# A change to a kernel

A Trainium2 kernel in raw Bass. Each change is traced through the code before it is run; then its result is given, and at the end why.

## The inputs

From the reference program:

~~~python
kernel_name = 'mk_macaron_d1_jaxref_r8_69cd41'
~~~

The reference program's inputs, by name, type and shape:

~~~text
L0_attn_hidden: float32 [8, 512, 128]
L0_attn_W_ctrl: float32 [128, 864]
L0_attn_b_ctrl: float32 [864]
L0_attn_W_block: float32 [64, 2, 2]
L0_attn_qconv_w: float32 [128, 4]
L0_attn_kconv_w: float32 [128, 4]
L0_attn_vconv_w: float32 [128, 4]
L0_attn_rms_m_w: float32 [8]
L0_attn_rms_v_w: float32 [128]
L0_attn_W_out: float32 [256, 128]
L0_attn_b_out: float32 [128]
L0_ffn_router_w: float32 [8, 128]
L0_ffn_gate_w: float32 [8, 512, 128]
L0_ffn_up_w: float32 [8, 512, 128]
L0_ffn_down_w: float32 [8, 128, 512]
~~~

## The kernel

This version passes the check below. Parts that the changes do not touch are left out, as marked.

~~~python
from contextlib import ExitStack
import numpy as np
import concourse.bass as bass
from concourse import mybir
P = 128
B, S, D = 8, 512, 128
H, HD, KT = 16, 8, 4
E, I = 8, 512
# ... lines 9 to 15 stand in the diff
    [0, D, D // 2, D, D, D, D, H, H, D]).tolist()
PAIR_ROWS = 5
HEAD_ROWS = 3 * HD + 2
FIRST = PAIR_ROWS * NPAIR + D
SECOND = HEAD_ROWS * H
# ... lines 21 to 26 left out
L_WB = L_BANG + 1
L_RMSV = L_WB + 4
L_RMSM = L_RMSV + 2
L_BOG = L_RMSM + HD
# ... lines 31 to 37 stand in the diff
TWO_PI_LO = TWO_PI - TWO_PI_HI
ROUND = 1.5 * 2 ** 23
PI_DOWN = 3.1415925
VEC_DOWN = 2.0 ** -20
VEC_CUT = 1e23
VEC_OVER = 2.0 ** 128 * VEC_DOWN ** 2
SCORE_FLOOR = -87.0
# ... lines 45 to 54 stand in the diff
RING_ROUTER2 = RING_ATT + NB * BLOCK_USES
def over(ap, axis, n):
    a = ap.unsqueeze(axis)
    shape = list(a.shape)
    shape[axis] = n
    return a.broadcast_to(shape)
class Chain:
    def __init__(self, eng, sem):
        self.eng, self.sem, self.base, self.k, self.saved = eng, sem, 0, 0, []
    def link(self, ins):
        ins.then_inc(self.sem, 1)
        self.k += 1
        self.eng.wait_ge(self.sem, self.base + self.k)
    def enter(self, i, per):
        self.saved.append((self.base, self.k))
        self.base, self.k = self.base + self.k + i * per, 0
    def leave(self, rounds, per):
        assert self.k == per, (self.k, per)
        self.base, k = self.saved.pop()
        self.k = k + rounds * per
def macaron_kernel(nc, hidden, w_ctrl, lane_consts, w_mem, w_vec, router_wt, gate_wt, up_wt, down_wt, out):
    ctx = ExitStack()
    with ctx:
        def sb(name, shape):
            return ctx.enter_context(nc.sbuf_tensor(name, shape, F32))
        def sem(name):
            return ctx.enter_context(nc.semaphore(name))
        X = sb("X", [P, TILES, D])
        gate_w = sb("gate_w", [P, E, I])
        up_w = sb("up_w", [P, E, I])
        down_w = sb("down_w", [P, E, CH, D])
        ctrl_w = sb("ctrl_w", [P, C_END])
        mem_w = sb("mem_w", [P, HD, 2 * D])
        vec_w = sb("vec_w", [P, 2, 2 * D])
        rout_w = sb("rout_w", [P, E])
# ... lines 90 to 102 stand in the diff
        qkv = region[:, 0:3 * HD * P].rearrange("p (s i t) -> p s i t", s=3, i=HD)
        reads = region[:, 0:HD * P].rearrange("p (t j) -> p t j", j=HD)
        memT = region[:, HD * P:2 * HD * P].rearrange("p (j t) -> p j t", j=HD)
        X0 = 3 * HD * P
        prod_q = region[:, X0:X0 + RD * 64].rearrange("p (t i j) -> p t i j", i=HD, j=HD)
# ... lines 108 to 114 stand in the diff
        qn = raw_f[:, 0:P * HD].rearrange("p (t i) -> p t i", i=HD)
        kb = raw_f[:, P * HD:2 * P * HD].rearrange("p (t i) -> p t i", i=HD)
        tail = sb("tail", [P, 3, HD, KT - 1])
        kx = sb("kx", [P, P, HD + 1])
# ... lines 119 to 123 left out
        upd = sb("upd", [P, 2, BB, P])
        xc = upd[:, :, :, :].rearrange("p c b t -> p (c b t)").rearrange("p (b d) -> p b d", d=D)
# ... lines 126 to 139 left out
        vec_sq = scr[:, :].rearrange("p (c t) -> p c t", t=P)
        rv = sb("rv", [P, B])
        vec_ss = sb("vec_ss", [P, B])
# ... lines 143 to 151 stand in the diff
        dve_step, pool_step = sem("dve_step"), sem("pool_step")
# ... lines 153 to 164 stand in the diff
            sem(n) for n in ("lanes_ready", "ang_reduced", "sincos_ready", "conv_ready", "conv_act",
                             "qk_squared", "qk_ssq", "qk_std"))
        rot_ready, vec_ready, vec_squared = sem("rot_ready"), sem("vec_ready"), sem("vec_squared")
        reads_ready, reads_squared, reads_ssq, reads_std, mem_ready = (
# ... lines 169 to 193 stand in the diff
                return turn[:, u % 2, :]
            def ln_turns(u, layer):
                pe.wait_ge(xn_ready, layer + 1)
                for half in range(2):
                    pe.wait_ge(turn_free, u[0] + half + 1)
                    for b in range(4):
                        last = pe.transpose(turn[:, (u[1] + half) % 2, b * P:(b + 1) * P],
                                            xc[:, 4 * half + b, :], ident)
                    last.then_inc(turned, 1)
            def router(u0, layer0, phase):
                with pe.Fori(0, NB) as n:
                    ln_turns((u0 + 4 * n, u0), layer0 + n)
                    pe.wait_ge(xnT_ready, 2 * (layer0 + n + 1))
                    for half in range(2):
                        pe.wait_ge(turn_free, u0 + 4 * n + 2 + half + 1)
                        for b in range(4):
                            t0 = (4 * half + b) * P
                            last = pe.matmul(turn[:, (u0 + half) % 2, b * E:(b + 1) * E],
                                             xnT_cur[:, t0:t0 + P], rout_w[:, :], start=True, stop=True)
# ... lines 213 to 248 stand in the diff
                    U = RING_ATT + n * BLOCK_USES
                    ln_turns((U, RING_ATT), NB + n)
                    pe.wait_ge(xnT_ready, 2 * (NB + n + 1))
                    s = RING_ATT + 2
                    for b in range(B):
                        for half in range(2):
                            pe.wait_ge(turn_free, U + 2 + 2 * b + half + 1)
                            c0, width = ((0, FIRST), (FIRST, SECOND))[half]
                            pe.matmul(turn[:, (s + half) % 2, 0:width], xnT_cur[:, b * P:(b + 1) * P],
                                      ctrl_w[:, c0:c0 + width], start=True, stop=True).then_inc(turned, 1)
                    pe.wait_ge(ctrl_ready, 2 * B * (n + 1))
                    u = 2 + 2 * B
                    def lane_group(u, cols):
                        pe.wait_ge(turn_free, U + u + 1)
                        for k, col in enumerate(cols):
                            last = pe.transpose(turn[0:P, (RING_ATT + u) % 2, k * P:(k + 1) * P], col, ident)
                        last.then_inc(turned, 1)
# ... lines 266 to 281 left out
                    for half in range(2):
                        pe.wait_ge(turn_free, U + u + 1)
                        for k in range(2):
                            for c in range(2):
                                last = pe.matmul(turn[:, (RING_ATT + u) % 2, 2 * k:2 * k + 2],
                                                 vec_sq[:, c * BB + 2 * half + k, :],
                                                 lc[:, L_PAIR:L_PAIR + 2], start=(c == 0), stop=(c == 1))
                        last.then_inc(turned, 1)
                        u += 1
                    pe.wait_ge(mem_ready, n + 1)
                    for bp in range(BB):
                        pe.wait_ge(turn_free, U + u + 1)
# ... lines 294 to 298 left out
                        for c in range(2):
                            last = pe.matmul(turn[:, bk, 2 * D:4 * D], vec_cut[:, c * BB + bp, :],
                                             vec_w[:, c, :], start=(c == 0), stop=(c == 1))
                        last.then_inc(turned, 1)
# ... lines 303 to 312 left out
        def _(act):
            def ln_part(layer, n8):
                act.wait_ge(centered, layer + 1)
                act.activation(sq, xc, ACT.Square).then_inc(squared, 1)
                act.wait_ge(var_ready, layer + 1)
                act.activation(stats[:, 1, :], stats[:, 0, :], ACT.Sqrt, bias=eps_ln,
                               scale=1.0 / D).then_inc(std_ready, 1)
            def router(u0, layer0, phase):
                with act.Fori(0, NB) as n:
# ... lines 322 to 329 stand in the diff
                        act.sem_inc(turn_free, 1)
                    for half in range(2):
                        act.wait_ge(turned, u0 + 4 * n + 2 + half + 1)
                        act.activation(router_tmp[:, 0, ds(n * B + half * 4, 4), :],
                                       turn[:, (u0 + half) % 2, 0:4 * E].rearrange("p (b e) -> p b e", e=E),
# ... lines 335 to 349 stand in the diff
                    ln_part(NB + n, None)
                    for half in range(2):
                        act.wait_ge(turned, U + half + 1)
                        act.activation(xnT_cur[:, half * 4 * P:(half + 1) * 4 * P],
                                       turn[:, (RING_ATT + half) % 2, :], ACT.Copy).then_inc(xnT_ready, 1)
                        act.wait_ge(xnT_ready, 2 * (NB + n) + half + 1)
                        act.sem_inc(turn_free, 1)
                    act.wait_ge(att_free, n + 1)
                    for b in range(B):
                        for half in range(2):
                            act.wait_ge(turned, U + 2 + 2 * b + half + 1)
                            src = turn[:, (RING_ATT + half) % 2, :]
                            if half == 0:
                                act.activation(pair_rows[:, :, b, :], src[:, 0:FIRST - D].rearrange(
                                    "p (r m) -> p r m", m=NPAIR), ACT.Copy)
                                last = act.activation(gate[:, b, :], src[:, FIRST - D:FIRST], ACT.Copy)
                            else:
                                last = act.activation(head_rows[:, :, b, :], src[:, 0:SECOND].rearrange(
                                    "p (r h) -> p r h", h=H), ACT.Copy)
                            last.then_inc(ctrl_ready, 1)
                            act.wait_ge(ctrl_ready, 2 * (B * n + b) + half + 1)
                            act.sem_inc(turn_free, 1)
                    u = 2 + 2 * B
                    def src(u, k0, k1):
                        return turn[:, (RING_ATT + u) % 2, k0 * P:k1 * P]
                    for part3 in range(3):
                        for i0 in (0, 4):
                            act.wait_ge(turned, U + u + 1)
                            for i in range(4):
                                col = L_BQKV + part3 * HD + i0 + i
                                last = act.activation(raw[:, part3, i0 + i, KT - 1:], src(u, i, i + 1), ACT.Identity,
                                                      bias=lc[:, col:col + 1])
                            last.then_inc(turn_free, 1)
# ... lines 383 to 415 left out
                    for half in range(2):
                        act.wait_ge(turned, U + u + 1)
                        act.activation(vec_ss[:, 4 * half:4 * half + 4], src(u, 0, 4)[:, 0:4], ACT.Copy)
                        act.activation(rv[:, 4 * half:4 * half + 4], src(u, 0, 4)[:, 0:4], ACT.Sqrt, bias=eps_vec,
                                       scale=1.0 / D).then_inc(vstd_ready, 1)
                        act.wait_ge(vstd_ready, 2 * n + half + 1)
                        act.sem_inc(turn_free, 1)
# ... lines 423 to 429 left out
                    for bp in range(BB):
                        act.wait_ge(turned, U + u + 1)
                        act.activation(ym[:, 2 * bp:2 * bp + 2, :],
                                       src(u, 0, 2).rearrange("p (b d) -> p b d", d=D), ACT.Copy)
                        for b2 in range(2):
                            last = act.activation(yv[:, 2 * bp + b2, :], src(u, 2 + b2, 3 + b2), ACT.Copy,
                                                  scale=rv[:, 2 * bp + b2:2 * bp + b2 + 1])
                        last.then_inc(y_ready, 1)
                        act.wait_ge(y_ready, BB * n + bp + 1)
                        act.sem_inc(turn_free, 1)
# ... lines 440 to 446 left out
            router(RING_ROUTER2, 2 * NB, 1)
            experts(1)
        @block.vector
# ... lines 450 to 458 stand in the diff
                dve.wait_ge(std_ready, layer + 1)
                link(dve.reciprocal(stats[:, 3, :], stats[:, 1, :]))
                dve.tensor_tensor(xc, xc, over(stats[:, 3, :], 2, D), ALU.mult).then_inc(xn_ready, 1)
            def router(u0, layer0, phase):
# ... lines 463 to 474 stand in the diff
                link(dve.tensor_reduce(top, lg, AX.X, ALU.max))
                link(dve.tensor_tensor(z, lg, per_tile(top), ALU.subtract))
                dve.tensor_scalar(z, z, SCORE_FLOOR, None, ALU.max).then_inc(shifted, 1)
                dve.wait_ge(shifted, phase + 1)
                def pick(m, scores):
                    link(dve.tensor_reduce(top, scores, AX.X, ALU.max))
                    link(dve.tensor_tensor(m, scores, per_tile(top), ALU.is_equal))
                    link(dve.tensor_tensor(m, m, over(order[:, :], 1, TILES), ALU.mult))
                    link(dve.tensor_reduce(top, m, AX.X, ALU.max))
                    link(dve.tensor_tensor(m, m, per_tile(top), ALU.is_equal))
# ... lines 485 to 529 stand in the diff
                dve.wait_ge(ctrl_ready, 2 * B * (n + 1))
                dve.tensor_tensor(gate[:, :, :], gate[:, :, :], over(lc[:, L_BOG:L_BOG + D], 1, B),
                                  ALU.add).then_inc(og_biased, 1)
                link(dve.tensor_copy(raw[:, :, :, 0:KT - 1], tail[:, :, :, :]))
                u = 2 + 2 * B + 6
                dve.wait_ge(turn_free, U + u + RING_CREDIT)
                for j in range(KT):
                    for s in range(3):
                        for i in range(HD):
                            col = L_CONV + (s * HD + i) * KT + j
                            w = lc[:, col:col + 1]
                            src = raw[:, s, i, j:j + P]
                            dst = qkv[:, s, i, :]
                            if j == 0:
                                if s == 0 and i == 0:
                                    dve.wait_ge(turned, U + 2 + 2 * B + 12)
                                last = dve.tensor_scalar(dst, src, w, None, ALU.mult)
                            else:
                                last = dve.scalar_tensor_tensor(dst, src, w, dst, ALU.mult, ALU.add)
                    if j < KT - 1:
                        link(last)
                    else:
                        last.then_inc(conv_ready, 1)
                link(dve.tensor_copy(tail[:, :, :, :], raw[:, :, :, P:P + KT - 1]))
                dve.wait_ge(turn_free, U + 2 + 2 * B + 12 + RING_CREDIT)
# ... lines 555 to 560 left out
                dve.tensor_scalar(cos_a[:, :], cos_a[:, :], np.pi / 2, None, ALU.add).then_inc(ang_reduced, 1)
                dve.wait_ge(qk_squared, n + 1)
                dve.tensor_reduce(norms[:, :, :], qk_sq.rearrange("p s i t -> p s t i"), AX.X,
                                  ALU.add).then_inc(qk_ssq, 1)
# ... lines 565 to 575 left out
                for c in range(2):
# ... lines 577 to 582 left out
                    u0, u1 = (upd[:, k].rearrange("p b t -> p (b t)") for k in range(2))
                    dve.scalar_tensor_tensor(r0, part[:, 0, :], -1.0, u0, ALU.mult, ALU.mult)
                    last = dve.tensor_tensor(r1, part[:, 1, :], u1, ALU.mult)
# ... lines 586 to 589 left out
                for half in range(P // HT):
# ... lines 591 to 593 left out
                    per = 4
# ... lines 595 to 617 left out
                dve.sem_inc(reads_ready, 1)
                dve.wait_ge(reads_squared, n + 1)
                dve.tensor_reduce(norms[:, 0, :], reads_sq, AX.X, ALU.add).then_inc(reads_ssq, 1)
                dve.wait_ge(reads_std, n + 1)
                link(dve.reciprocal(norms[:, 0, :], norms[:, 0, :]))
                dve.tensor_tensor(memT.rearrange("p j t -> p t j"), reads, over(norms[:, 0, :], 2, HD),
                                  ALU.mult).then_inc(mem_ready, 1)
# ... lines 625 to 627 left out
                dve.tensor_tensor(rv[:, :], rv[:, :], vec_ss[:, :], ALU.mult).then_inc(rv_ready, 1)
# ... lines 629 to 635 left out
                dve.sem_inc(att_free, 1)
# ... lines 637 to 641 left out
            dve.memset(tail[:, :, :, :], 0.0)
            dve.memset(states[:, 0, 0:HD, :], 0.0)
            dve.memset(kx[:, :, HD], 1.0)
# ... lines 645 to 654 stand in the diff
            for j in range(HD):
                dve.tensor_scalar(mem_w[:, j, :], mem_w[:, j, :], lc[:, L_RMSM + j:L_RMSM + j + 1], None, ALU.mult)
            for c in range(2):
                last = dve.tensor_scalar(vec_w[:, c, :], vec_w[:, c, :], lc[:, L_RMSV + c:L_RMSV + c + 1], None,
                                         ALU.mult)
            link(last)
            dve.sem_inc(att_free, 1)
# ... lines 662 to 668 left out
            experts(1)
        @block.gpsimd
        def _(pool):
# ... lines 672 to 677 stand in the diff
                pool.wait_ge(att_free, n + 1)
                pool.nop(nofuse=True)
                chain.enter(n, PER)
                link(pool.tensor_copy(vec[:, 0, :], vec[:, P, :]))
                pool.nop(nofuse=True)
                with pool.Fori(0, P) as t:
# ... lines 684 to 689 left out
                    c_t = cand[:, :, :, ds(t, 1)].rearrange("p c b t -> p c (b t)")
                    link(pool.tensor_tensor(nxt, vsum[:, :, :], c_t, ALU.add))
                chain.leave(P, 3)
# ... lines 693 to 698 stand in the diff
    lanes_bh = lambda a: np.tile(a, (B, 1))
    lanes_bp = lambda a: np.tile(a, (2, 1))
    q = bc[C_Q:C_A].reshape(3, H, HD).transpose(1, 0, 2).reshape(H, 3 * HD)
# ... lines 702 to 708 left out
    lc[:, L_WB:L_RMSV] = lanes_bp(x["L0_attn_W_block"].reshape(NPAIR, 4))
    lc[:, L_RMSV:L_RMSM] = lanes_bp(x["L0_attn_rms_v_w"].reshape(NPAIR, 2))
    lc[:, L_RMSM:L_BOG] = x["L0_attn_rms_m_w"]
# ... lines 712 to 718 stand in the diff
    by_head = lambda c0: c0 + np.arange(D).reshape(H, HD).T.ravel()
    return np.concatenate([by_pair(C_UG), np.arange(C_ANG, C_CAND), by_pair(C_CAND), np.arange(C_OG, C_END),
                           by_head(C_Q), by_head(C_K), by_head(C_V), np.arange(C_A, C_OG)])
# ... lines 722 to 751 left out
~~~

## The check

Each version is built for the chip and then run in the instruction-level simulator with its race detector on. The run must end, and the outputs must be finite and agree with the reference within bounds. A version can fail by a data race, a semaphore race, a deadlock, NaN or inf, wrong values, a read of memory that it has not written, or a refusal by the build. The simulator fills memory that was never written with NaN and refuses most reads of bytes that still belong to an earlier tile.

## Change 1, to the kernel above

~~~diff
--- before.py
+++ after.py
@@ -9,7 +9,13 @@
 CH = I // P
 NB = S // P
 TILES = NB * B
-G = TILES // 4
+TOP_K = 2
+TOK = TILES * P
+SLOT_TILES = TOK * TOP_K // P + E
+R = 8
+GATHER_LOOPS = SLOT_TILES // R
+ADD_TILES = R // TOP_K
+ADD_LOOPS = TILES // ADD_TILES
 NPAIR = D // 2
 BB = B // 2
 C_UG, C_ANG, C_CAND, C_Q, C_K, C_V, C_A, C_BE, C_OG, C_END = np.cumsum(
@@ -31,7 +37,10 @@
 L_BOUT = L_BOG + D
 L_ID = L_BOUT + D
 L_PAIR = L_ID + P
-L_END = L_PAIR + 2
+L_IOTA = L_PAIR + 2
+L_TOK = L_IOTA + P
+L_TRI = L_TOK + TILES
+L_END = L_TRI + P
 LN_EPS, RMS_EPS, NORM_EPS = 1e-5, 1e-6, 1e-12
 TWO_PI = 2 * np.pi
 TWO_PI_HI = 6.28125
@@ -45,10 +54,15 @@
 ALU = mybir.AluOpType
 ACT = mybir.ActivationFunctionType
 F32 = mybir.dt.float32
+U32 = mybir.dt.uint32
+I32 = mybir.dt.int32
 AX = mybir.AxisListType
 ds = bass.ds
-RING_CREDIT, H_CREDIT, DOWN_CREDIT, ACC_CREDIT, COPY_CREDIT = 2, 2, 4, 2, 1
-ROUTER_USES = 4 * NB + 1
+RING_CREDIT = 2
+ROWS_CREDIT = R
+X_CREDIT, UP_CREDIT, SILU_CREDIT, H_CREDIT, TURN_CREDIT, HT_CREDIT, DOWN_CREDIT, EO_CREDIT = 1, 2, 2, 2, 2, 2, 2, 1
+STORES = 4
+ROUTER_USES = 4 * NB + 3
 BLOCK_USES = 2 + 16 + 12 + 2 + 4
 RING_ROUTER1 = 0
 RING_ATT = ROUTER_USES
@@ -90,13 +104,24 @@
         lc = sb("lc", [P, L_END])
         ident = lc[:, L_ID:L_ID + P]
         ones = sb("ones", [P, P])
-        xnT_all = sb("xnT_all", [P, TILES * P])
         xnT_cur = sb("xnT_cur", [P, B * P])
         stats = sb("stats", [P, 4, B])
-        tok_w = sb("tok_w", [P, TILES, E])
+        tok_w = sb("tok_w", [P, TOP_K, TILES])
+        place = sb("place", [P, 3, TOP_K, TILES])
+        base_tile = sb("base_tile", [P, 4, E])
+        onehot = sb("onehot", [P, 4, P + SLOT_TILES])
+        slot_of = ctx.enter_context(nc.sbuf_tensor("slot_of", [P, TOP_K, TILES], U32))
+        token_of = ctx.enter_context(nc.sbuf_tensor("token_of", [P, SLOT_TILES], U32))
+        ids_now = ctx.enter_context(nc.sbuf_tensor("ids_now", [P, R], U32))
+        expert_f = sb("expert_f", [P, SLOT_TILES])
+        expert_of = ctx.enter_context(nc.sbuf_tensor("expert_of", [P, SLOT_TILES], I32))
         sums = sb("sums", [P, 4, 2 * E])
-        silu = sb("silu", [P, 2, 4 * P])
-        hT = sb("hT", [P, 4, 4 * P])
+        rows = sb("rows", [P, R, D])
+        xsT = sb("xsT", [P, 2, P])
+        silu = sb("silu", [P, 2, I])
+        hid = sb("hid", [P, 2, I])
+        hT = sb("hT", [P, 2, I])
+        eo = sb("eo", [P, STORES, D])
         region = sb("region", [P, B * C_OG])
         pair_rows = region[:, 0:PAIR_ROWS * B * NPAIR].rearrange("p (r b m) -> p r b m", b=B, m=NPAIR)
         head_rows = region[:, PAIR_ROWS * B * NPAIR:].rearrange("p (r b h) -> p r b h", b=B, h=H)
@@ -108,7 +133,7 @@
         reads_sq = region[:, X0:X0 + HD * P].rearrange("p (t j) -> p t j", j=HD)
         ym = region[:, X0:X0 + B * D].rearrange("p (b d) -> p b d", d=D)
         yv = region[:, X0 + B * D - 0:X0 + 2 * B * D].rearrange("p (b d) -> p b d", d=D)
-        router_tmp = region[:, 0:10 * TILES * E].rearrange("p (k m e) -> p k m e", k=10, e=E)
+        router_tmp = region[:, 0:16 * TILES * E].rearrange("p (k m e) -> p k m e", k=16, e=E)
         gate = sb("gate", [P, B, D])
         raw_f = sb("raw_f", [P, 3 * HD * (P + KT - 1)])
         raw = raw_f[:, :].rearrange("p (s i t) -> p s i t", s=3, i=HD)
@@ -143,9 +168,10 @@
         vec_cut = sb("vec_cut", [P, 2 * BB, P])
         epsv = sb("epsv", [P, 4])
         order = sb("order", [P, E])
-        gate_ps = ctx.enter_context(nc.psum_tensor("gate_ps", [P, 2, 4 * P], F32))
-        up_ps = ctx.enter_context(nc.psum_tensor("up_ps", [P, 2, 4 * P], F32))
-        eo_ps = ctx.enter_context(nc.psum_tensor("eo_ps", [P, 2, 4, D], F32))
+        gate_ps = ctx.enter_context(nc.psum_tensor("gate_ps", [P, 2, I], F32))
+        up_ps = ctx.enter_context(nc.psum_tensor("up_ps", [P, 2, I], F32))
+        xt_ps = ctx.enter_context(nc.psum_tensor("xt_ps", [P, 4 * P], F32))
+        eo_ps = ctx.enter_context(nc.psum_tensor("eo_ps", [P, 4 * P], F32))
         turn = ctx.enter_context(nc.psum_tensor("turn", [P, 2, 4 * P], F32))
         x_in, c_in, w_in, e_in, x_out = sem("x_in"), sem("c_in"), sem("w_in"), sem("e_in"), sem("x_out")
         consts_ready = sem("consts_ready")
@@ -153,12 +179,20 @@
         centered, squared, var_ready, std_ready, xn_ready = (
             sem(n) for n in ("centered", "squared", "var_ready", "std_ready", "xn_ready"))
         turned, turn_free = sem("turned"), sem("turn_free")
-        xnT_ready, xnT_copied = sem("xnT_ready"), sem("xnT_copied")
+        xnT_ready = sem("xnT_ready")
         logits_ready, shifted, exps_ready, colsums_ready, tokw_ready = (
             sem(n) for n in ("logits_ready", "shifted", "exps_ready", "colsums_ready", "tokw_ready"))
         sums_seen = sem("sums_seen")
-        gate_ready, up_ready, silu_ready, h_ready, down_done, acc_done, group_done = (
-            sem(n) for n in ("gate_ready", "up_ready", "silu_ready", "h_ready", "down_done", "acc_done", "group_done"))
+        masks_ready, prefix_ready, onehot_ready, onehot_used, token_of_ready, slots_ready = (
+            sem(n) for n in ("masks_ready", "prefix_ready", "onehot_ready", "onehot_used", "token_of_ready",
+                             "slots_ready"))
+        x_turned, xsT_ready, gate_ready, up_ready, silu_ready, h_ready, h_turned, hT_ready, down_done, eo_ready = (
+            sem(n) for n in ("x_turned", "xsT_ready", "gate_ready", "up_ready", "silu_ready", "h_ready", "h_turned",
+                             "hT_ready", "down_done", "eo_ready"))
+        xn_stored = sem("xn_stored")
+        rows_in = [sem(f"rows_in{k}") for k in range(R)]
+        eo_stored = [sem(f"eo_stored{k}") for k in range(STORES)]
+        rows_added, group_done = sem("rows_added"), sem("group_done")
         att_free, ctrl_ready, og_biased, gate_sig = (
             sem(n) for n in ("att_free", "ctrl_ready", "og_biased", "gate_sig"))
         lanes_ready, ang_reduced, sincos_ready, conv_ready, conv_act, qk_squared, qk_ssq, qk_std = (
@@ -169,25 +203,40 @@
             sem(n) for n in ("reads_ready", "reads_squared", "reads_ssq", "reads_std", "mem_ready"))
         vstd_ready, rv_ready, y_ready = sem("vstd_ready"), sem("rv_ready"), sem("y_ready")
         block = ctx.enter_context(nc.Block())
-        hid = hidden.rearrange("b (n t) d -> t n b d", t=P)
+        xn_dram = nc.dram_tensor("xn_dram", [TOK, D], F32).ap()
+        eo_dram = nc.dram_tensor("eo_dram", [SLOT_TILES * P, D], F32).ap()
+        x_src = hidden.rearrange("b (n t) d -> t n b d", t=P)
         res = out.rearrange("b (n t) d -> t n b d", t=P)
         @block.sync
         def _(sp):
             sp.dma_start(lc[:, :], lane_consts).then_inc(c_in, 16)
             sp.dma_start(rout_w[:, :], router_wt).then_inc(c_in, 16)
             for n in range(NB):
-                sp.dma_start(X[:, n * B:(n + 1) * B, :], hid[:, n]).then_inc(x_in, 16)
+                sp.dma_start(X[:, n * B:(n + 1) * B, :], x_src[:, n]).then_inc(x_in, 16)
             sp.dma_start(gate_w[:, :, :], gate_wt).then_inc(e_in, 16)
             sp.dma_start(up_w[:, :, :], up_wt).then_inc(e_in, 16)
             sp.dma_start(down_w[:, :, :, :], down_wt).then_inc(e_in, 16)
             sp.dma_start(ctrl_w[:, :], w_ctrl).then_inc(w_in, 16)
             sp.dma_start(mem_w[:, :, :], w_mem).then_inc(w_in, 16)
             sp.dma_start(vec_w[:, :, :], w_vec).then_inc(w_in, 16)
-            for g in range(G):
-                sp.wait_ge(group_done, G + g + 1)
-                b0 = 4 * (g % 2)
-                sp.dma_start(res[:, g // 2, b0:b0 + 4], X[:, 4 * g:4 * g + 4, :]).then_inc(x_out, 16)
-            sp.wait_ge(x_out, 16 * G)
+            def experts(phase):
+                for n in range(NB):
+                    sp.wait_ge(xn_ready, 2 * NB * phase + n + 1)
+                    sp.dma_start(xn_dram[n * B * P:(n + 1) * B * P, :].rearrange("(b t) d -> t b d", t=P),
+                                 xc).then_inc(xn_stored, 16)
+                with sp.Fori(0, GATHER_LOOPS) as i:
+                    for k in range(R):
+                        sp.wait_ge(eo_ready, phase * SLOT_TILES + i * R + k + 1 + EO_CREDIT)
+                        sp.dma_start(eo_dram[ds(i * (R * P) + k * P, P), :],
+                                     eo[:, k % STORES, :]).then_inc(eo_stored[k % STORES], 16)
+            experts(0)
+            experts(1)
+            for g in range(ADD_LOOPS):
+                sp.wait_ge(group_done, ADD_LOOPS + g + 1)
+                n, b0 = g * ADD_TILES // B, g * ADD_TILES % B
+                sp.dma_start(res[:, n, b0:b0 + ADD_TILES],
+                             X[:, g * ADD_TILES:(g + 1) * ADD_TILES, :]).then_inc(x_out, 16)
+            sp.wait_ge(x_out, 16 * ADD_LOOPS)
         @block.tensor
         def _(pe):
             def bank(u):
@@ -213,36 +262,81 @@
                         last.then_inc(turned, 1)
                 u = u0 + 4 * NB
                 pe.wait_ge(turn_free, u + 1)
+                pe.wait_ge(masks_ready, phase + 1)
+                masks = router_tmp[:, 5].rearrange("p m e -> p (m e)")
+                pe.matmul(turn[:, u % 2, 0:TILES * E], lc[:, L_TRI:L_TRI + P], masks, start=True, stop=True)
+                pe.matmul(turn[:, u % 2, TILES * E:2 * TILES * E], ones[:, :], masks,
+                          start=True, stop=True).then_inc(turned, 1)
+                u += 1
+                pe.wait_ge(turn_free, u + 1)
                 pe.wait_ge(colsums_ready, phase + 1)
                 pe.matmul(turn[:, u % 2, 0:2 * E], ones[:, :], sums[:, 0, :],
                           start=True, stop=True).then_inc(turned, 1)
+                u += 1
+                pe.wait_ge(turn_free, u + 1)
+                def tokens(i, start=False, stop=False):
+                    for k in range(4):
+                        pe.wait_ge(onehot_ready, phase * TOP_K * TILES + i * 4 + k + 1)
+                        pe.matmul(turn[:, u % 2, 0:SLOT_TILES], onehot[:, k, 0:P], onehot[:, k, P:],
+                                  start=start and k == 0, stop=stop and k == 3,
+                                  skip_group_check=True).then_inc(onehot_used, 1)
+                loops = TOP_K * TILES // 4
+                tokens(0, start=True)
+                with pe.Fori(1, loops - 1) as i:
+                    tokens(i)
+                tokens(loops - 1, stop=True)
+                pe.wait_ge(onehot_used, (phase + 1) * TOP_K * TILES + 4)
+                pe.sem_inc(turned, 1)
             def experts(phase):
+                j0 = phase * SLOT_TILES
                 pe.wait_ge(e_in, 48)
-                pe.wait_ge(xnT_copied, NB * (phase + 1) + COPY_CREDIT)
-                with pe.Fori(0, G) as g:
-                    toks = xnT_all[:, ds(g * 4 * P, 4 * P)]
-                    q0 = (phase * G + g) * E * CH
-                    k0 = (phase * G + g) * E
-                    def down(q):
-                        e, c = q // CH, q % CH
-                        pe.wait_ge(h_ready, q0 + q + 1 + H_CREDIT)
-                        if c == 0:
-                            pe.wait_ge(acc_done, k0 + e + 1)
-                        for t in range(4):
-                            last = pe.matmul(eo_ps[:, e % 2, t, :], hT[:, q % 4, t * P:(t + 1) * P],
-                                             down_w[:, e, c, :], start=(c == 0 and t == 0),
-                                             stop=(c == CH - 1), skip_group_check=True)
-                        last.then_inc(down_done, 1)
-                    for q in range(E * CH):
-                        e, c = q // CH, q % CH
-                        pe.wait_ge(h_ready, q0 + q + 1)
-                        pe.matmul(gate_ps[:, q % 2, :], gate_w[:, e, c * P:(c + 1) * P], toks,
-                                  start=True, stop=True).then_inc(gate_ready, 1)
-                        pe.matmul(up_ps[:, q % 2, :], up_w[:, e, c * P:(c + 1) * P], toks,
-                                  start=True, stop=True).then_inc(up_ready, 1)
-                        if q:
-                            down(q - 1)
-                    down(E * CH - 1)
+                pe.wait_ge(slots_ready, phase + 1)
+                pe.wait_ge(turn_free, phase * (RING_ROUTER2 - RING_ROUTER1) + ROUTER_USES + RING_CREDIT)
+                def turn_rows(i, k):
+                    pe.wait_ge(rows_in[k % R], 16 * (phase * (GATHER_LOOPS + ADD_LOOPS) + i + k // R + 1))
+                    pe.wait_ge(xsT_ready, j0 + i * R + k + X_CREDIT)
+                    pe.transpose(xt_ps[:, 0:P], rows[:, k % R, :], ident).then_inc(x_turned, 1)
+                def gate_up(i, k):
+                    e = pe.value_load(expert_of[0:1, ds(i * R + k, 1)], min_val=0, max_val=E - 1)
+                    pe.wait_ge(xsT_ready, j0 + i * R + k + 1 + X_CREDIT)
+                    pe.wait_ge(silu_ready, j0 + i * R + k + 1)
+                    pe.matmul(gate_ps[:, k % 2, :], xsT[:, k % 2, :],
+                              gate_w[:, ds(e, 1), :].rearrange("p a i -> p (a i)"),
+                              start=True, stop=True).then_inc(gate_ready, 1)
+                    pe.wait_ge(h_ready, j0 + i * R + k + 1)
+                    pe.matmul(up_ps[:, k % 2, :], xsT[:, k % 2, :],
+                              up_w[:, ds(e, 1), :].rearrange("p a i -> p (a i)"),
+                              start=True, stop=True).then_inc(up_ready, 1)
+                def turn_hidden(i, k):
+                    pe.wait_ge(h_ready, j0 + i * R + k + 1 + H_CREDIT)
+                    pe.wait_ge(hT_ready, j0 + i * R + k + 1)
+                    for c in range(CH):
+                        last = pe.transpose(turn[:, k % 2, c * P:(c + 1) * P], hid[:, k % 2, c * P:(c + 1) * P], ident)
+                    last.then_inc(h_turned, 1)
+                def down(i, k):
+                    e = pe.value_load(expert_of[0:1, ds(i * R + k, 1)], min_val=0, max_val=E - 1)
+                    pe.wait_ge(hT_ready, j0 + i * R + k + 1 + HT_CREDIT)
+                    pe.wait_ge(eo_ready, j0 + i * R + k + EO_CREDIT)
+                    for c in range(CH):
+                        last = pe.matmul(eo_ps[:, 0:D], hT[:, k % 2, c * P:(c + 1) * P],
+                                         down_w[:, ds(e, 1), c, :].rearrange("p a d -> p (a d)"),
+                                         start=(c == 0), stop=(c == CH - 1))
+                    last.then_inc(down_done, 1)
+                turn_rows(0, 0)
+                turn_rows(0, 1)
+                gate_up(0, 0)
+                def body(i, last=False):
+                    for k in range(R):
+                        if not last or k + 2 < R:
+                            turn_rows(i, k + 2)
+                        if not last or k + 1 < R:
+                            gate_up(i, k + 1)
+                        turn_hidden(i, k)
+                        down(i, k)
+                with pe.Fori(0, GATHER_LOOPS - 1) as i:
+                    body(i)
+                body(GATHER_LOOPS - 1, last=True)
+                pe.wait_ge(hT_ready, j0 + SLOT_TILES + HT_CREDIT)
             def attention():
                 pe.wait_ge(w_in, 48)
                 with pe.Fori(0, NB) as n:
@@ -322,8 +416,6 @@
                     ln_part(layer0 + n, None)
                     for half in range(2):
                         act.wait_ge(turned, u0 + 4 * n + half + 1)
-                        if half == 0:
-                            act.wait_ge(xnT_copied, phase * NB + n + 1)
                         act.activation(xnT_cur[:, half * 4 * P:(half + 1) * 4 * P],
                                        turn[:, (u0 + half) % 2, :], ACT.Copy).then_inc(xnT_ready, 1)
                         act.wait_ge(xnT_ready, 2 * (layer0 + n) + half + 1)
@@ -335,15 +427,35 @@
                                        ACT.Copy).then_inc(turn_free, 1)
                 act.wait_ge(shifted, phase + 1)
                 act.activation(router_tmp[:, 2], router_tmp[:, 1], ACT.Exp).then_inc(exps_ready, 1)
-                act.wait_ge(turned, u0 + 4 * NB + 1)
-                act.activation(sums[:, 1, :], turn[:, (u0 + 4 * NB) % 2, 0:2 * E], ACT.Copy).then_inc(turn_free, 1)
+                u = u0 + 4 * NB
+                act.wait_ge(turned, u + 1)
+                act.activation(router_tmp[:, 8:10].rearrange("p k m e -> p (k m e)"), turn[:, u % 2, :],
+                               ACT.Copy).then_inc(turn_free, 1)
+                act.wait_ge(turned, u + 2)
+                act.activation(sums[:, 1, :], turn[:, (u + 1) % 2, 0:2 * E], ACT.Copy).then_inc(turn_free, 1)
+                act.wait_ge(turned, u + 3)
+                act.activation(token_of[:, :], turn[:, u % 2, 0:SLOT_TILES], ACT.Copy).then_inc(token_of_ready, 1)
+                act.wait_ge(token_of_ready, phase + 1)
+                act.sem_inc(turn_free, 1)
             def experts(phase):
-                with act.Fori(0, G) as g:
-                    q0 = (phase * G + g) * E * CH
-                    for q in range(E * CH):
-                        act.wait_ge(gate_ready, q0 + q + 1)
-                        act.wait_ge(h_ready, q0 + q + 1)
-                        act.activation(silu[:, q % 2, :], gate_ps[:, q % 2, :], ACT.Silu).then_inc(silu_ready, 1)
+                j0 = phase * SLOT_TILES
+                def gate_silu(i, k):
+                    act.wait_ge(gate_ready, j0 + i * R + k + 1)
+                    act.wait_ge(h_ready, j0 + i * R + k + 1)
+                    act.activation(silu[:, k % 2, :], gate_ps[:, k % 2, :], ACT.Silu).then_inc(silu_ready, 1)
+                def copy_hidden(i, k):
+                    act.wait_ge(h_turned, j0 + i * R + k + 1 + TURN_CREDIT)
+                    act.wait_ge(down_done, j0 + i * R + k + 1)
+                    act.activation(hT[:, k % 2, :], turn[:, k % 2, :], ACT.Copy).then_inc(hT_ready, 1)
+                def body(i, last=False):
+                    for k in range(R):
+                        if not last or k + 1 < R:
+                            gate_silu(i, k + 1)
+                        copy_hidden(i, k)
+                gate_silu(0, 0)
+                with act.Fori(0, GATHER_LOOPS - 1) as i:
+                    body(i)
+                body(GATHER_LOOPS - 1, last=True)
             def attention():
                 with act.Fori(0, NB) as n:
                     U = RING_ATT + n * BLOCK_USES
@@ -450,9 +562,11 @@
         def _(dve):
             chain = Chain(dve, dve_step)
             link = chain.link
-            def layernorm(layer, x_block):
+            def layernorm(layer, x_block, stored=None):
                 link(dve.tensor_reduce(stats[:, 0, :], x_block, AX.X, ALU.add))
                 link(dve.tensor_scalar(stats[:, 2, :], stats[:, 0, :], 1.0 / D, None, ALU.mult))
+                if stored is not None:
+                    dve.wait_ge(xn_stored, 16 * (stored + 1))
                 dve.tensor_tensor(xc, x_block, over(stats[:, 2, :], 2, D), ALU.subtract).then_inc(centered, 1)
                 dve.wait_ge(squared, layer + 1)
                 dve.tensor_reduce(stats[:, 0, :], sq, AX.X, ALU.add).then_inc(var_ready, 1)
@@ -463,12 +577,10 @@
                 chain_per = 3
                 with dve.Fori(0, NB) as n:
                     chain.enter(n, chain_per)
-                    layernorm(layer0 + n, X[:, ds(n * B, B), :])
-                    dve.wait_ge(xnT_ready, 2 * (layer0 + n + 1))
-                    dve.tensor_copy(xnT_all[:, ds(n * B * P, B * P)], xnT_cur[:, :]).then_inc(xnT_copied, 1)
+                    layernorm(layer0 + n, X[:, ds(n * B, B), :], stored=phase * NB + n)
                 chain.leave(NB, chain_per)
                 dve.wait_ge(turn_free, u0 + 4 * NB + RING_CREDIT)
-                lg, z, ex, m1, m2, rank, z2, w = (router_tmp[:, k] for k in range(8))
+                lg, z, ex, m1, m2, both, z2, w, before, whole, pos, ping, tmp = (router_tmp[:, k] for k in range(13))
                 top = sums[:, 2:4, :].rearrange("p a e -> p (a e)")
                 def per_tile(a):
                     return over(a, 2, E)
@@ -485,45 +597,109 @@
                 pick(m1, z)
                 link(dve.scalar_tensor_tensor(z2, m1, -1e4, z, ALU.mult, ALU.add))
                 pick(m2, z2)
-                link(dve.tensor_tensor(m1, m1, m2, ALU.add))
+                dve.tensor_tensor(both, m1, m2, ALU.add).then_inc(masks_ready, 1)
+                dve.wait_ge(masks_ready, phase + 1)
                 dve.wait_ge(exps_ready, phase + 1)
-                link(dve.tensor_tensor(w, m1, ex, ALU.mult))
+                link(dve.tensor_tensor(w, both, ex, ALU.mult))
                 link(dve.tensor_reduce(top, w, AX.X, ALU.add))
                 link(dve.reciprocal(top, top))
                 link(dve.tensor_tensor(w, w, per_tile(top), ALU.mult))
                 link(dve.tensor_reduce(sums[:, 0, 0:E], w.rearrange("p m e -> p e m"), AX.X, ALU.add))
-                dve.tensor_reduce(sums[:, 0, E:2 * E], m1.rearrange("p m e -> p e m"), AX.X,
+                dve.tensor_reduce(sums[:, 0, E:2 * E], both.rearrange("p m e -> p e m"), AX.X,
                                   ALU.add).then_inc(colsums_ready, 1)
-                dve.wait_ge(turn_free, u0 + ROUTER_USES + RING_CREDIT)
+                dve.wait_ge(turn_free, u0 + 4 * NB + 1 + RING_CREDIT)
+                link(dve.tensor_tensor(pos, before, whole, ALU.subtract))
+                src, dst = whole, ping
+                step = 1
+                while step < TILES:
+                    dve.tensor_copy(dst[:, 0:step, :], src[:, 0:step, :])
+                    link(dve.tensor_tensor(dst[:, step:, :], src[:, step:, :], src[:, 0:TILES - step, :], ALU.add))
+                    src, dst = dst, (tmp if dst is ping else ping)
+                    step *= 2
+                link(dve.tensor_tensor(pos, pos, src, ALU.add))
+                dve.wait_ge(turn_free, u0 + 4 * NB + 2 + RING_CREDIT)
                 cnt, tot = sums[:, 1, E:2 * E], sums[:, 1, 0:E]
+                need, first, acc, _ = (base_tile[:, k, :] for k in range(4))
+                link(dve.tensor_scalar(need, cnt, P / 2 - 0.5, 1.0 / P, ALU.add, ALU.mult))
+                link(dve.tensor_scalar(need, need, ROUND, None, ALU.add))
+                link(dve.tensor_scalar(need, need, ROUND, None, ALU.subtract))
+                link(dve.memset(first, 0.0))
+                for e in range(1, E):
+                    link(dve.tensor_tensor(first[:, e:e + 1], first[:, e - 1:e], need[:, e - 1:e], ALU.add))
+                link(dve.tensor_scalar(acc, first, float(P), None, ALU.mult))
+                link(dve.tensor_tensor(pos, pos, over(acc, 1, TILES), ALU.add))
                 link(dve.tensor_scalar(cnt, cnt, 1.0, None, ALU.max))
                 link(dve.reciprocal(cnt, cnt))
                 link(dve.scalar_tensor_tensor(tot, tot, 0.5, cnt, ALU.mult, ALU.mult))
-                link(dve.tensor_tensor(tok_w[:, :, :], m1, over(tot, 1, TILES), ALU.mult))
+                for k, m in enumerate((m1, m2)):
+                    link(dve.tensor_tensor(tmp, m, pos, ALU.mult))
+                    link(dve.tensor_reduce(place[:, 0, k, :], tmp, AX.X, ALU.add))
+                    link(dve.tensor_tensor(tmp, m, over(tot, 1, TILES), ALU.mult))
+                    link(dve.tensor_reduce(tok_w[:, k, :], tmp, AX.X, ALU.add))
+                num, tile, row = (place[:, k] for k in range(3))
+                link(dve.tensor_scalar(tile, num, P / 2 - 0.5, 1.0 / P, ALU.subtract, ALU.mult))
+                link(dve.tensor_scalar(tile, tile, ROUND, None, ALU.add))
+                link(dve.tensor_scalar(tile, tile, ROUND, None, ALU.subtract))
+                link(dve.scalar_tensor_tensor(row, tile, -float(P), num, ALU.mult, ALU.add))
+                dve.tensor_copy(slot_of[:, :, :], num)
+                tiles = lc[:, L_IOTA:L_IOTA + SLOT_TILES]
+                link(dve.tensor_scalar(expert_f[:, :], tiles, first[:, 1:2], None, ALU.is_ge))
+                for e in range(2, E):
+                    link(dve.scalar_tensor_tensor(expert_f[:, :], tiles, first[:, e:e + 1], expert_f[:, :],
+                                                  ALU.is_ge, ALU.add))
+                dve.tensor_copy(expert_of[:, :], expert_f[:, :]).then_inc(slots_ready, 1)
+                with dve.Fori(0, TILES // 2) as i:
+                    for k in range(4):
+                        m, c = i * 2 + k // TOP_K, k % TOP_K
+                        dve.wait_ge(onehot_used, phase * TOP_K * TILES + i * 4 + k + 1)
+                        dve.tensor_scalar(onehot[:, k, 0:P], lc[:, L_IOTA:L_IOTA + P], row[:, c, ds(m, 1)], None,
+                                          ALU.is_equal)
+                        dve.tensor_scalar(onehot[:, k, P:], tiles, tile[:, c, ds(m, 1)],
+                                          lc[:, ds(m + L_TOK, 1)], ALU.is_equal, ALU.mult).then_inc(onehot_ready, 1)
             def experts(phase):
-                with dve.Fori(0, G) as g:
-                    q0 = (phase * G + g) * E * CH
-                    k0 = (phase * G + g) * E
-                    for q in range(E * CH):
-                        e, c = q // CH, q % CH
-                        dve.wait_ge(silu_ready, q0 + q + 1)
-                        dve.wait_ge(up_ready, q0 + q + 1)
-                        dve.wait_ge(down_done, q0 + q + 1)
-                        dve.tensor_tensor(hT[:, q % 4, :], silu[:, q % 2, :], up_ps[:, q % 2, :],
-                                          ALU.mult).then_inc(h_ready, 1)
-                        if c == 1 and e > 0:
-                            accumulate(g, k0, q0, e - 1)
-                    accumulate(g, k0, q0, E - 1)
-                    dve.wait_ge(acc_done, k0 + E + ACC_CREDIT)
+                j0 = phase * SLOT_TILES
+                def copy_rows(i, k):
+                    dve.wait_ge(x_turned, j0 + i * R + k + 1 + ROWS_CREDIT)
+                    dve.wait_ge(up_ready, j0 + i * R + k + 1)
+                    dve.tensor_copy(xsT[:, k % 2, :], xt_ps[:, 0:P]).then_inc(xsT_ready, 1)
+                def hidden_product(i, k):
+                    dve.wait_ge(silu_ready, j0 + i * R + k + 1 + SILU_CREDIT)
+                    dve.wait_ge(up_ready, j0 + i * R + k + 1 + UP_CREDIT)
+                    dve.wait_ge(h_turned, j0 + i * R + k + 1)
+                    dve.tensor_tensor(hid[:, k % 2, :], silu[:, k % 2, :], up_ps[:, k % 2, :],
+                                      ALU.mult).then_inc(h_ready, 1)
+                def copy_out(i, k):
+                    dve.wait_ge(down_done, j0 + i * R + k + 1 + DOWN_CREDIT)
+                    dve.wait_ge(eo_stored[k % STORES], 16 * ((j0 + i * R + k) // STORES + 1)
+                                if isinstance(i, int) else i * (16 * R // STORES) + 16 * ((j0 + k) // STORES + 1))
+                    dve.tensor_copy(eo[:, k % STORES, :], eo_ps[:, 0:D]).then_inc(eo_ready, 1)
+                def body(i, last=False):
+                    for k in range(R):
+                        if not last or k + 2 < R:
+                            copy_rows(i, k + 2)
+                        if not last or k + 1 < R:
+                            hidden_product(i, k + 1)
+                        copy_out(i, k)
+                copy_rows(0, 0)
+                copy_rows(0, 1)
+                hidden_product(0, 0)
+                with dve.Fori(0, GATHER_LOOPS - 1) as i:
+                    body(i)
+                body(GATHER_LOOPS - 1, last=True)
+                per = 2
+                with dve.Fori(0, ADD_LOOPS) as i:
+                    chain.enter(i, per)
+                    for k in range(R):
+                        c, t = k // ADD_TILES, k % ADD_TILES
+                        dve.wait_ge(rows_in[k], 16 * (phase * (GATHER_LOOPS + ADD_LOOPS) + GATHER_LOOPS + i + 1))
+                        x = X[:, ds(i * ADD_TILES + t, 1), :].rearrange("p a d -> p (a d)")
+                        last = dve.scalar_tensor_tensor(x, rows[:, k, :], tok_w[:, c, ds(i * ADD_TILES + t, 1)], x,
+                                                        ALU.mult, ALU.add)
+                        if t == ADD_TILES - 1:
+                            link(last)
+                            dve.sem_inc(rows_added, ADD_TILES)
                     dve.sem_inc(group_done, 1)
-            def accumulate(g, k0, q0, e):
-                dve.wait_ge(down_done, q0 + (e + 1) * CH + DOWN_CREDIT)
-                dve.wait_ge(acc_done, k0 + e + ACC_CREDIT)
-                for t in range(4):
-                    x = X[:, ds(g * 4 + t, 1), :].rearrange("p a d -> p (a d)")
-                    last = dve.scalar_tensor_tensor(x, eo_ps[:, e % 2, t, :],
-                                                    tok_w[:, ds(g * 4 + t, 1), e], x, ALU.mult, ALU.add)
-                last.then_inc(acc_done, 1)
+                chain.leave(ADD_LOOPS, per)
             def att_block(n):
                 U = RING_ATT + n * BLOCK_USES
                 layernorm(NB + n, X[:, ds(n * B, B), :])
@@ -645,10 +821,20 @@
             link(dve.memset(delta[:, :], 0.0))
             dve.sem_inc(consts_ready, 1)
             dve.sem_inc(turn_free, RING_CREDIT)
+            dve.sem_inc(x_turned, ROWS_CREDIT)
+            dve.sem_inc(rows_added, ROWS_CREDIT)
+            dve.sem_inc(xsT_ready, X_CREDIT)
+            dve.sem_inc(up_ready, UP_CREDIT)
+            dve.sem_inc(silu_ready, SILU_CREDIT)
             dve.sem_inc(h_ready, H_CREDIT)
+            dve.sem_inc(h_turned, TURN_CREDIT)
+            dve.sem_inc(hT_ready, HT_CREDIT)
             dve.sem_inc(down_done, DOWN_CREDIT)
-            dve.sem_inc(acc_done, ACC_CREDIT)
-            dve.sem_inc(xnT_copied, COPY_CREDIT)
+            dve.sem_inc(eo_ready, EO_CREDIT)
+            dve.sem_inc(onehot_used, 4)
+            dve.sem_inc(xn_stored, 16)
+            for k in range(STORES):
+                dve.sem_inc(eo_stored[k], 16)
             dve.wait_ge(x_in, 16 * NB)
             router(RING_ROUTER1, 0, 0)
             dve.wait_ge(w_in, 48)
@@ -672,6 +858,43 @@
             chain = Chain(pool, pool_step)
             link = chain.link
             link(pool.memset(vec[:, P, :], 0.0))
+            def gathers(phase):
+                loops0 = phase * (GATHER_LOOPS + ADD_LOOPS)
+                pool.wait_ge(token_of_ready, phase + 1)
+                pool.wait_ge(xn_stored, 16 * (NB * (phase + 1) + 1))
+                if phase:
+                    pool.wait_ge(rows_added, R * ADD_LOOPS * phase + ROWS_CREDIT)
+                def all_rows_in(i, first):
+                    for k in range(R):
+                        pool.wait_ge(rows_in[k], 16 * (loops0 + first + i))
+                        pool.nop(nofuse=True)
+                def fetch(i, first, table, src, free, free0):
+                    link(pool.tensor_copy(*table))
+                    pool.nop(nofuse=True)
+                    for k in range(R):
+                        pool.wait_ge(free, free0 + i * R + k + 1)
+                        pool.nop(nofuse=True)
+                        pool.indirect_dma_start(
+                            out=rows[:, k, :], out_offset=None, in_=src,
+                            in_offset=bass.IndirectOffsetOnAxis(ap=ids_now[:, k:k + 1], axis=0),
+                        ).then_inc(rows_in[k], 16)
+                fetch(0, 0, (ids_now[:, :], token_of[:, 0:R]), xn_dram, x_turned, phase * SLOT_TILES)
+                with pool.Fori(1, GATHER_LOOPS) as i:
+                    chain.enter(i - 1, 1)
+                    all_rows_in(i, 0)
+                    fetch(i, 0, (ids_now[:, :], token_of[:, ds(i * R, R)]), xn_dram, x_turned, phase * SLOT_TILES)
+                chain.leave(GATHER_LOOPS - 1, 1)
+                for k in range(STORES):
+                    pool.wait_ge(eo_stored[k], 16 * (SLOT_TILES // STORES * (phase + 1) + 1))
+                with pool.Fori(0, ADD_LOOPS) as i:
+                    chain.enter(i, 1)
+                    all_rows_in(i, GATHER_LOOPS)
+                    fetch(i, GATHER_LOOPS,
+                          (ids_now[:, :].rearrange("p (c t) -> p c t", c=TOP_K),
+                           slot_of[:, :, ds(i * ADD_TILES, ADD_TILES)]),
+                          eo_dram, rows_added, phase * R * ADD_LOOPS)
+                chain.leave(ADD_LOOPS, 1)
+            gathers(0)
             PER = 1 + 3 * P
             with pool.Fori(0, NB) as n:
                 pool.wait_ge(rot_ready, n + 1)
@@ -693,6 +916,7 @@
                 pool.tensor_scalar(vec_cut[:, :, :], vec[:, 1:P + 1, :].rearrange("p t c -> p c t"),
                                    VEC_CUT, -VEC_CUT, ALU.min, ALU.max).then_inc(vec_ready, 1)
             chain.leave(NB, PER)
+            gathers(1)
 def lane_constants(x):
     bc = x["L0_attn_b_ctrl"]
     lc = np.zeros((P, L_END), np.float32)
@@ -712,7 +936,10 @@
     lc[:, L_BOG:L_BOUT] = bc[C_OG:C_END]
     lc[:, L_BOUT:L_ID] = x["L0_attn_b_out"]
     lc[:, L_ID:L_PAIR] = np.eye(P, dtype=np.float32)
-    lc[:, L_PAIR:L_END] = np.repeat(np.eye(2, dtype=np.float32), NPAIR, axis=0)
+    lc[:, L_PAIR:L_IOTA] = np.repeat(np.eye(2, dtype=np.float32), NPAIR, axis=0)
+    lc[:, L_IOTA:L_TOK] = np.arange(P)
+    lc[:, L_TOK:L_TRI] = np.arange(TOK).reshape(TILES, P).T
+    lc[:, L_TRI:L_END] = np.triu(np.ones((P, P), np.float32), 1)
     return lc
 def control_columns():
     by_pair = lambda c0: c0 + np.arange(D).reshape(NPAIR, 2).T.ravel()
~~~

### Trace

1. The diff, hunk by hunk.
 - Constants: TOP_K=2, TOK=4096, SLOT_TILES=72, R=8, GATHER_LOOPS=9, ADD_TILES=4, ADD_LOOPS=8, ROUTER_USES=19; `lc` gains L_IOTA, L_TOK, L_TRI.
 - SBUF: `xnT_all` goes; `hT` and `tok_w` shrink; `place`, `onehot`, `slot_of`, `token_of`, `rows`, `xsT`, `hid`, `eo` and others arrive. `router_tmp` grows to 16 planes.
 - PSUM: `gate_ps`, `up_ps`, `turn` two banks each, `xt_ps`, `eo_ps` one each.
 - Semaphores: `xnT_copied` and `acc_done` go; `masks_ready`, `onehot_*`, `xn_stored`, `rows_in`, `eo_stored` and others arrive.
 - sync: stores `xc` to `xn_dram`, `eo` to `eo_dram`.
 - tensor: prefix, token and per-tile expert matmuls.
 - scalar: `xnT_copied` wait removed; new copies and pipeline.
 - vector: router loop loses `wait_ge(xnT_ready, ...)` and the `xnT_all` copy, gains `stored=`; slot arithmetic and expert pipeline.
 - gpsimd: gathers. Host: new constants.

2. Space. `xnT_all` frees 16 KiB and `hT` 4 KiB. Additions are about 4 KiB `rows`, 4 `hid`, 2 `eo`, 1 `xsT`, 3.2 `onehot`, 1.2 `lc`, and small tables, so the total falls. PSUM uses 2+2+1+1+2 = 8 banks. The region holds 8*736 = 5888 floats and `router_tmp` needs 4096.

3. Turn ring. Uses per router are 16+3 = 19, so RING_ATT=19 and RING_ROUTER2=163; both keep the old parity (17 and 161). The masks use is u0+16, column sums u0+17, tokens u0+18. Token use waits `turn_free >= u0+19`: two credits plus uses 0..16, which are the earlier tenants of its bank. Experts wait for all 19 plus 2 credits, and leave through `hT_ready, j0 + SLOT_TILES + HT_CREDIT`. Ring is consistent.

4. Slot arithmetic. `triu(...,1)` as lhsT gives an exclusive prefix within a tile; the doubling scan takes steps 1,2,4,8,16 over ping, tmp, ping, tmp, ping, and `pos = before - whole + scan` is right. `need`: count 1 gives 64.5/128 → 1, 128 gives 1.496 → 1, 0 gives 0. Tile: 127 → 0, 128 → 1. The sum of tiles cannot exceed 72. Empty slots receive token 0, a valid row, and their expert index is at most 7. Numerically sound.

5. Onehot handshake. Credit 4; trip i=0 waits 1..4, trip 7 waits 29..32, the last 61..64; PE increments once per matmul, 64 per phase, and waits for 68 at the end of phase 0. Both pointer scalars are fp32, as the Trainium skill's VectorE page requires of two [P,1] scalars in one instruction (they must share a dtype).

6. Expert pipeline. For tile j, `copy_rows` waits `up_ready >= j+1` (credit 2, so up j-2 is done, the last reader of that `xsT` slot). `turn_rows` waits j copies through `xsT_ready`. `hidden_product` waits `h_turned >= j+1` for slot j%2; `copy_hidden` waits `down_done >= j+1`. `down` waits `eo_ready >= j+1`, which is j copies. `eo` is guarded by `eo_stored[k % STORES]`, one semaphore per in-flight slot. No cycle shows for j=0,1,2: up 0 precedes copy 2, copy 1 precedes transpose 2. The last trip skips only nonexistent tiles.

7. Gathers. `all_rows_in` holds `ids_now` until the eight loads have landed, at 16*i for i=1..8, then 16*9 for the first add trip. `rows` is freed by `x_turned` (credit 8) and `rows_added` (4+4 per trip). The reads of `eo_dram` wait 16*(18+1) on each store semaphore. These close.

8. The removed vector waits. The old loop ended each trip with
 `dve.wait_ge(xnT_ready, 2 * (layer0 + n + 1))`. Besides serving the copy, did it protect anything else? `ln_turns` on PE reads `xc[:, 4 * half + b, :]`; ACT raises `xnT_ready` only after `turned`, so that wait also told VectorE that PE had finished reading `xc`. The next trip overwrites `xc` with `dve.tensor_tensor(xc, x_block, ..., ALU.subtract)`.

9. What now stands before that overwrite? Phase 0, n=0: the mult raises `xn_ready` to 1. PE passes `pe.wait_ge(xn_ready, layer + 1)` and begins eight transposes. sync passes its own `xn_ready` wait and issues the store. VectorE, n=1: reduces X into `stats`, scales, then `dve.wait_ge(xn_stored, 16 * (stored + 1))` with stored=1, value 32: the 16 credit plus the store of block 0. That store depends on `xn_ready` alone, and no PE instruction takes part. Then VectorE writes `xc`.

10. Could another line close it? `squared`, `var_ready` and `std_ready` of n=1 come after the subtract has been issued. `std_ready` of n=1 does follow ACT's `turned` waits for n=0, so the later mult is ordered after the transposes; the subtract is not. The `std_ready` of n=0 precedes the transposes. The two chain links are VectorE increments to itself. The Fori is per engine and no barrier is printed. The engines run independently, as the Trainium skill's architecture page states, ordered only by semaphores.

11. Is it also unordered in the middle and last trips? For n=2 the wait is 48, for n=3 it is 64; each counts stores only. PE's second half can still be running while the store proceeds. In phase 1 the pattern repeats at 96, 112, 128. So blocks 0, 1 and 2 of each phase have PE reads of `xc` that no chain orders before the subtract. In the simulator's timing a store of about 2 µs probably outlasts the transposes, so the values may come out right, yet nothing enforces it.

12. Other removed wait: `act.wait_ge(xnT_copied, ...)` guarded `xnT_cur` against the vector copy, which is gone. PE's reads of `xnT_cur` are covered, since ACT has waited `turned` for the logits of trip n before trip n+1 writes.

13. Weighing. Every other handshake traced closes. One hole remains: the `xc` write in router trip n+1 against PE's transposes of trip n. It is met first in router 0, before any expert work, and is a missing order, not a wrong count. The forecast is a data race on `xc`; the remaining doubt is whether the detector judges order or only actual overlap in time.

Verdict before the run: it fails with a data race (chance of passing: 22 in 100).

### Result

The version failed with a data race.

~~~text
RaceCondition: Single-core race (core 0)
WRITE(upd) without proper synchronization with prior op READ(upd) which is PE instruction #1, but this WRITE is only synchronized with PE instructions through #0.
Prior Instruction I-292 :  PE Matmult wait:S[turn_free]>=R[PE_tmp_289] out=[dt.float32@turn_set:[[1024, 128], [1, 128]]] in=[dt.float32@lc_set+397:[[815, 128], [1, 128]], dt.float32@upd_set:[[1024, 128], [1, 128]]] start_tensor_calc=True stop_tensor_calc=True is_transpose=True tile_size=(128, 128) tile_position=(0, 0) 
Current Instruction I-3936 : DVE TensorTensor wait:S[xn_stored]>=R[DVE_tmp_3933] out=[dt.float32@upd_set:[[1024, 128], [1, 1024]]] in=[dt.float32@X_set:R[DVE_tmp_3920][[4096, 128], [1, 1024]], dt.float32@stats_set+16:[[32, 128], [1, 8], [0, 128]]] op=AluOpType.subtract  update:S[centered]++1
~~~

## Trying a fix

Steps 8 to 10 found this fault. `upd` backs `xc`; DVE I-3936 is the subtract waiting on `xn_stored`, and PE I-292 the transpose reading `xc`. The repair must order PE's reads before that write; `xnT_ready`, raised after both `turned` waits, supplies it.

~~~diff
--- before.py
+++ after.py
@@ -579,4 +579,5 @@
                     chain.enter(n, chain_per)
                     layernorm(layer0 + n, X[:, ds(n * B, B), :], stored=phase * NB + n)
+                    dve.wait_ge(xnT_ready, 2 * (layer0 + n + 1))
                 chain.leave(NB, chain_per)
                 dve.wait_ge(turn_free, u0 + 4 * NB + RING_CREDIT)
~~~

ACT raises `xnT_ready` twice per layer, each time after a `turned` wait, so the target `2 * (layer0 + n + 1)` covers all eight transposes before the next subtract. `xn_stored` still covers the store's read. ACT and PE need nothing later from VectorE to reach the count, so no cycle forms, and `chain_per` stays 3. The remaining risk is a fault in the long, unrun gather and expert pipeline, which the first message would have hidden. Chance of passing: 77 in 100.

The patched version passed the check.

The run confirms that the restored wait orders `xc`'s rewrite after PE's transposes; the patched version was not run on a chip. The patch cures the fault. The wait also holds the next trip's reduce of `X` and its scaling, which do not touch `xc`. Beside `dve.wait_ge(xn_stored, 16 * (stored + 1))`, with the previous layer's count, it would leave those two free; no run tested that place.

## Why change 1 failed

The rule that decides the case is that engines run independently unless a semaphore orders them. It comes from the Trainium skill's architecture page, which calls unsynchronised concurrent access to the same memory a real hazard. Before the change, `dve.wait_ge(xnT_ready, 2 * (layer0 + n + 1))` protected `xc`. A chip could transpose overwritten rows; whether the store's latency would hide it was not run.

The trace in hindsight. The forecast was right, by the right cause. Steps 8 to 10 decided it: the removed wait, the store-only wait, and the failure of any other line to order the subtract. The recounted 32, 48, 64 and 96, 112, 128 hold, as do 68 for `onehot_used` and 16*19 for `eo_stored`.

Step 8 is false in "The old loop ended each trip with" the `xnT_ready` wait: the `dve.tensor_copy(xnT_all...` followed it as the last instruction. Its conclusion stands. Step 3 calls uses 0..16 the earlier tenants of the token use's bank; only the even ones are, since the two banks alternate, but the wait covers them, so the ring is still consistent.

Step 11's "probably outlasts the transposes" is a guess about timing, not run. The result settles step 13's doubt: the message reports missing order. Step 13's "One hole remains" agrees with the run of the patched version, which passed with that wait alone restored.

To carry over. When a copy is deleted, check what its wait also ordered: here a wait on ScalarE's evacuation semaphore was the only proof that PE had finished reading a buffer that VectorE rewrites in the next trip. A new reader's semaphore, such as a store's, vouches for that reader and for what is ordered before it, not for another reader that may still be running beside it.
